# A change to a kernel

A Trainium2 kernel in raw Bass. Each change is traced through the code before it is run; then its result is given, and at the end why.

## The inputs

From the reference program:

~~~python
kernel_name = 'mk_seq_preln_d1_jaxref_r4_89ed1e'
_drawn_inputs = setup_inputs
def setup_inputs(seed: int=0):
    np.random.seed(seed)
    _w = jnp.asarray
    def _L0_attn_setup():
        import jax, jax.numpy as jnp
        import numpy as np
        ALPHA = 1.2
        A = 1.0
        BANDWIDTH = 1.0
        D_INTRINSIC = 2
        SPHERE_RADIUS = 1.0
        NUM_HEADS = 16
        HIDDEN = 256
        HEAD_DIM = HIDDEN // NUM_HEADS
        EPS = 1e-07
        def _l2norm(t):
            n = jnp.sqrt(jnp.sum(t * t, axis=-1, keepdims=True))
            return t / jnp.maximum(n, 1e-12)
        key = jax.random.key(seed)
        k1, k2, k3, k4, k5 = jax.random.split(key, 5)
        B, S = (2, 512)
        scale = 0.02
        return {'x': jax.random.normal(k1, (B, S, HIDDEN), dtype=jnp.float32), 'w_qkv': jax.random.normal(k2, (3 * HIDDEN, HIDDEN), dtype=jnp.float32) * scale, 'b_qkv': jnp.zeros((3 * HIDDEN,), dtype=jnp.float32), 'w_out': jax.random.normal(k3, (HIDDEN, HIDDEN), dtype=jnp.float32) * scale, 'b_out': jnp.zeros((HIDDEN,), dtype=jnp.float32)}
    _L0_attn_in = _L0_attn_setup()
    def _L0_ffn_setup():
        import jax, jax.numpy as jnp
        import numpy as np
        TOP_K = 2
        key = jax.random.key(seed)
        ks = jax.random.split(key, 8)
        B, S, D = (2, 512, 256)
        N_r, N_s = (16, 2)
        u = jax.random.normal(ks[0], (B, S, D), dtype=jnp.float32)
        centroids = jax.random.normal(ks[1], (N_r, D), dtype=jnp.float32)
        expert_biases = jnp.zeros((N_r,), dtype=jnp.float32)
        Wr = jax.random.normal(ks[2], (N_r, D, D), dtype=jnp.float32) * (1.0 / np.sqrt(D))
        br = jax.random.normal(ks[3], (N_r, D), dtype=jnp.float32) * 0.01
        Ws = jax.random.normal(ks[4], (N_s, D, D), dtype=jnp.float32) * (1.0 / np.sqrt(D))
        bs = jax.random.normal(ks[5], (N_s, D), dtype=jnp.float32) * 0.01
        return {'u': u, 'centroids': centroids, 'expert_biases': expert_biases, 'Wr': Wr, 'br': br, 'Ws': Ws, 'bs': bs}
    _L0_ffn_in = _L0_ffn_setup()
    _d = {'L0_attn_x': _L0_attn_in['x'], 'L0_attn_w_qkv': _L0_attn_in['w_qkv'], 'L0_attn_b_qkv': _L0_attn_in['b_qkv'], 'L0_attn_w_out': _L0_attn_in['w_out'], 'L0_attn_b_out': _L0_attn_in['b_out'], 'L0_ffn_centroids': _L0_ffn_in['centroids'], 'L0_ffn_expert_biases': _L0_ffn_in['expert_biases'], 'L0_ffn_Wr': _L0_ffn_in['Wr'], 'L0_ffn_br': _L0_ffn_in['br'], 'L0_ffn_Ws': _L0_ffn_in['Ws'], 'L0_ffn_bs': _L0_ffn_in['bs']}
    _x0 = _d['L0_attn_x']
    _d['L0_attn_x'] = jax.random.normal(jax.random.fold_in(jax.random.key(seed), 1), (2, 2048, 256), dtype=_x0.dtype)
    del _x0
    return _d
def setup_inputs(seed=0):
    import zlib
    import numpy as np
    out = dict(_drawn_inputs(seed))
    spreads = {'L0_attn_b_qkv': (0.0, 0.1),
     'L0_attn_b_out': (0.0, 0.1),
     'L0_ffn_expert_biases': (0.0, 0.8)}
    factors = {'L0_attn_w_qkv': 8.0, 'L0_ffn_br': 8.0, 'L0_ffn_bs': 8.0}
    for name, (base, spread) in spreads.items():
        noise = np.random.default_rng([zlib.crc32(name.encode()), seed]).standard_normal(out[name].shape)
        drawn = base * np.exp(spread * noise) if base else spread * noise
        out[name] = jnp.asarray(drawn.astype(out[name].dtype))
    for name, factor in factors.items():
        out[name] = (out[name] * factor).astype(out[name].dtype)
    return out
~~~

## The kernel

This version passes the check below. Parts that the changes do not touch are left out, as marked.

~~~python
import concourse.bass as bass
from concourse import mybir
from contextlib import ExitStack
def pre_ln_arccos_attention_moe_kernel(nc, x, w_qkv, b_qkv, w_out, b_out, centroids, expert_biases,
                                       Wr, br, Ws, bs, out):
    fp32 = mybir.dt.float32
    bf16 = mybir.dt.bfloat16
    i32 = mybir.dt.int32
    ALU = mybir.AluOpType
    ACT = mybir.ActivationFunctionType
    AX = mybir.AxisListType
    B, S, D = x.shape
    P = 128
    HD = 16
    H = D // HD
    NH = B * H
    KT = S // P
    BT = KT // 2
    NB = 2 * NH
    KC = D // P
    NR = Wr.shape[0]
    NS = Ws.shape[0]
    G = 4
    NG = B * S // (G * P)
    GPB = NG // B
# ... lines 26 to 33 left out
    qk_parts = nc.dram_tensor("qk_parts", (2, 3, NH, HD, S), bf16, kind="Internal").ap()
    head_out = nc.dram_tensor("head_out", (NH, 4, 32, 512), fp32, kind="Internal").ap()
    row_scale = nc.dram_tensor("row_scale", (NH, 4, 512), fp32, kind="Internal").ap()
    v_park = nc.dram_tensor("v_park", (KT, P, D), fp32, kind="Internal").ap()
    NE = NR + 1
    NC = (NE + 1) // 2
    NX = NR + NS
    expert_w = nc.dram_tensor("expert_w", (NC, P, KC, 2 * D), fp32, kind="Internal").ap()
    ctx = ExitStack()
    with ctx:
# ... lines 44 to 50 left out
        V = sb("V", [P, NH, KT, HD], fp32)
# ... lines 52 to 57 left out
        NBIAS = 4 * D + NR
        bias3 = sb("bias3", [3, NBIAS], bf16)
        ones3 = sb("ones3", [3, P], bf16)
# ... lines 61 to 68 left out
        identb = sb("identb", [P, P], bf16)
# ... lines 70 to 73 left out
        def carve(dims, dt=fp32, parts=P):
# ... lines 75 to 80 left out
            assert at[0] <= 2 * BT * S
# ... lines 82 to 88 left out
        psum = pb("psum", [P, 8, 512], fp32)
# ... lines 90 to 92 left out
        w_t = late[:, 0:KC * 3 * D].rearrange("p (k n) -> p k n", k=KC)
# ... lines 94 to 162 left out
        assert TURNS == 2
        def real(k, j):
            return not isinstance(k, int) or 0 <= 2 * G * k + j < NT
        def weight_piece(i):
            bank = banks[i % 2]
            if i < 6:
                return w_t[:, :, i * P:(i + 1) * P], bank[:, 0:KC * P].rearrange("p (k n) -> p k n", k=KC)
# ... lines 170 to 198 left out
        def store_parts(sp, k, m):
            hold(sp, pt0_ok, (2 * k + m) * G + G)
            hold(sp, pt1_ok, (2 * k + m) * G + G)
            for c in range(4):
                for p in range(3):
                    dst = qk_parts[c // 2, p, bass.ds((k // (GPB // 2)) * H + c % 2 * 8, 8), :,
                                   bass.ds((k % (GPB // 2)) * 2 * GT + m * GT, GT)]
                    sp.dma_start(dst, parts_t[m][:, p * 4 + c, :]).then_inc(parts_out[m], 16)
        with nc.Block() as block:
            @block.gpsimd
            def _(pool):
# ... lines 210 to 215 left out
                nc.gpsimd.memset(identb[:, :], 0.0).then_inc(made, 1)
                nc.gpsimd.memset(ones3[:, :], 1.0).then_inc(made, 1)
# ... lines 218 to 222 left out
                for m in (ident, identb):
# ... lines 224 to 257 left out
            def _(sp):
# ... lines 259 to 262 left out
                for a, b, src in ((0, 3 * D, b_qkv), (3 * D, 4 * D, b_out), (4 * D, NBIAS, expert_biases)):
                    sp.dma_start(bias_row[:, a:b], src.rearrange("(a n) -> a n", a=1)).then_inc(b_in, 16)
                for dst, src in ((wo_nat, w_out.rearrange("(c p) d -> p c d", p=P)), (cen_nat, centroids),
                                 (be_rows[0:NR, :], br), (be_rows[NR:NX, :], bs)):
                    sp.dma_start(dst, src).then_inc(e_in, 16)
                sp.wait_ge(bias_ok, 5)
                for i in range(3):
                    sp.dma_start(bias3[i:i + 1, :], bias_part[i]).then_inc(b3_in, 16)
# ... lines 271 to 273 left out
            def _(act):
                for i in range(0, 8, 2):
                    act.wait_ge(w_ps, i + 1)
                    dst, src = weight_piece(i)
                    nc.scalar.activation(dst, src, ACT.Copy).then_inc(w_sb[0], 1)
# ... lines 279 to 327 left out
            def _(dve):
# ... lines 329 to 395 left out
                for i in range(1, 8, 2):
                    dve.wait_ge(w_ps, i + 1)
                    dst, src = weight_piece(i)
                    nc.vector.tensor_copy(dst, src).then_inc(w_sb[1], 1)
# ... lines 400 to 405 left out
            def _(pe):
                pe.wait_ge(made, 11 + NR)
                pe.wait_ge(w_in, 16)
                for i in range(8):
# ... lines 410 to 413 left out
                    for kc in range(KC):
# ... lines 415 to 417 left out
                        elif i == 6:
# ... lines 419 to 436 left out
                def project(k, j):
# ... lines 438 to 443 left out
                    for dst, a, b, done in ((ps_qk[j % 2], 0, 2 * D, qk_ps), (ps_v[j % 2], 2 * D, 3 * D, v_ps)):
                        for c in range(KC):
                            mm = nc.tensor.matmul(dst, xn_t[j // G][:, c, q:q + P], w_t[:, c, a:b],
                                                  start=(c == 0), stop=(c == KC - 1))
                        mm.then_inc(done, 1)
                def parts_rows(k, j):
                    t = 2 * G * k + j
                    pe.wait_ge(low_ok, t + 1)
                    for half, (ok, ps) in enumerate(((pt0_ok, pt0_ps), (pt1_ok, pt1_ps))):
                        wait(pe, ok, t)
                        for b in range(8 * half, 8 + 4 * half):
                            mm = nc.tensor.transpose(ps_pt[half][:, (b - 8 * half) * P:(b - 8 * half + 1) * P],
                                                     parts[j % 4][:, b // 4, b % 4 * P:(b % 4 + 1) * P],
                                                     identb[:, :])
                        mm.then_inc(ps, 1)
# ... lines 459 to 464 left out
                slots(pe, slot)
                pe.wait_ge(b3_in, 48)
        nc.disable_value_cache = True
        ps_sum = banks[0]
        CW = 1024
        PER = S // CW
        ps_cos = [psum[:, 1 + 2 * b:3 + 2 * b, :].rearrange("p a b -> p (a b)") for b in range(2)]
        first = KC * 3 * D
        tk_x = late[:, first:first + D]
        tk_xt = late[:, first + D:first + 2 * D].rearrange("p (k n) -> p k n", k=KC)
        tk_qk = late[:, first + 2 * D:first + 4 * D]
        tk_rest = late[:, first + 4 * D:first + 6 * D]
        tk_parts = late[:, first + 6 * D:first + 9 * D].bitcast(bf16).rearrange("p (a n) -> p a n", a=3)
        tk_rows = late[:, first + 6 * D:first + 9 * D].bitcast(bf16).rearrange("p (a n) -> p a n", a=12)
        tk_v = late[:, first + 9 * D:first + 10 * D]
        assert first + 10 * D == NH // 2 * KT * HD
        late_v = late.rearrange("p (t h d) -> p t h d", t=KT, h=H)
        ps_tv = banks[5]
        ps_tqk = banks[6]
        tk_in = sem("tk_in")
        tk_xn = sem("tk_xn")
        tk_xt_ps = sem("tk_xt_ps")
        tk_xt_ok = sem("tk_xt_ok")
        tk_ps = sem("tk_ps")
        tk_raw = sem("tk_raw")
        tk_sq = sem("tk_sq")
        tk_qn = sem("tk_qn")
        tk_split = sem("tk_split")
        tk_low = sem("tk_low")
        tk_pt_ps = sem("tk_pt_ps")
        tk_pt_ok = sem("tk_pt_ok")
        tk_v_out = sem("tk_v_out")
        tk_out = sem("tk_out")
        tk_step = sem("tk_step")
        v_in = sem("v_in")
        TOKENS = KT
        cos_ps = sem("cos_ps")
        cos_ok = sem("cos_ok")
        square_ok = sem("square_ok")
        first_act = sem("first_act")
        first_pool = sem("first_pool")
        first_log = sem("first_log")
        log_ok = sem("log_ok")
        half_ok = sem("half_ok")
        sums_ok = sem("sums_ok")
        atan_ok = sem("atan_ok")
        log2_ok = sem("log2_ok")
        score_ok = sem("score_ok")
        nc_ok = sem("nc_ok")
        vp_ok = sem("vp_ok")
        sum_ps = sem("sum_ps")
        sum_ok = sem("sum_ok")
        head_stored = sem("head_stored")
# ... lines 518 to 524 stand in the diff
        assert at[0] <= BT * S
        w_ring = [room[:, i * 1024:(i + 1) * 1024].rearrange("p (k n) -> p k n", k=KC) for i in range(3)]
        side_den, side_nrow, side_scl = (room[0:4 * H, i * 512:(i + 1) * 512] for i in range(3))
        side_raw = room[:, 3072:3584].rearrange("p (c n) -> p c n", c=KC)
        side_scale = room[:, 3584:4096].rearrange("p (c n) -> p c n", c=KC)
        side_u = room[:, 3584:4096].rearrange("p (a d) -> p a d", a=2)
        ps_side = banks[5:7]
        ps_misc = banks[7]
        e_nat = rows2
        e_other = u2_t[:, :, :, :].rearrange("p h c n -> p (h c n)").rearrange("p (k n) -> p k n", k=KC)
        e_t = e_other
        cut = [0]
        def small(*dims):
            n = 2
            for d in dims:
                n *= d
            v = small2[:, cut[0]:cut[0] + n]
            cut[0] += n
            return v.rearrange("p (a d) -> p a d", a=2) if dims else v
        s_stat, s_mean = small(6), small(2)
        s_log, s_inv, s_tmp = small(), small(), small()
        s_top, s_sum, s_max = small(), small(), small()
        s_exp, s_eq, s_first, s_left = small(NR), small(NR), small(NR), small(NR)
        NQ = 2 * H + 1
        tk_stat, tk_mean = small2[:, 0:6], small2[:, 6:8]
        tk_sum, tk_inv, tk_tmp = (small2[:, 8 + i * NQ:8 + (i + 1) * NQ] for i in range(3))
        MAGIC = float(0x5f3759df)
        CHUNKS = {2: (0, 4), 3: (4, NC)}
        def halves(m):
            return [(c, h) for c in range(*CHUNKS.get(m, (0, 0))) for h in range(2)]
        en_in = sem("en_in")
        en_sum = sem("en_sum")
        et_ps = sem("et_ps")
        et_ok = sem("et_ok")
        et_out = sem("et_out")
        side_sums = sem("side_sums")
        side_scl_ok = sem("side_scl_ok")
        side_scl_out = sem("side_scl_out")
        side_in = sem("side_in")
        side_attn = sem("side_attn")
        side_y = sem("side_y")
        side_var = sem("side_var")
        side_inv = sem("side_inv")
        side_u_ok = sem("side_u_ok")
        side_u_ps = sem("side_u_ps")
        side_ut = sem("side_ut")
        side_l_ps = sem("side_l_ps")
        side_log = sem("side_log")
        side_l_ok = sem("side_l_ok")
        side_exp = sem("side_exp")
        side_gate = sem("side_gate")
        side_g_ps = sem("side_g_ps")
        side_gt = sem("side_gt")
# ... lines 578 to 588 left out
        def summed(m, beside, piece):
            return beside == "tail" and m in (0, 3) and piece == 1
# ... lines 591 to 599 left out
        assert at[0] <= BT * S
# ... lines 601 to 665 left out
        assert NS == 2 and NR % 4 == 0 and WEIGHTS < SIDE and NR == TOKENS
        def periods(engine, emit):
            for m in range(4):
                emit(0, m, "weights" if m == 3 else "")
            with engine.Fori(1, WEIGHTS - 1) as k:
                for m in range(4):
                    emit(k, m, "weights")
            for m in range(4):
                emit(WEIGHTS - 1, m, "weights")
            with engine.Fori(WEIGHTS, SIDE) as k:
                for m in range(4):
                    emit(k, m, "")
            for m in range(4):
                emit(SIDE, m, "tail")
            with engine.Fori(SIDE + 1, LAST) as k:
                for m in range(4):
                    emit(k, m, "tail")
            for m in range(4):
                emit(LAST, m, "tail")
        def expert(k, m):
            return 0 if isinstance(k, int) and k == 0 else 4 * (k - 1) + m + 1
        def has(k, m):
            return not (isinstance(k, int) and 4 * k + m >= NB)
        def new_token(k, m):
            return not (isinstance(k, int) and (expert(k, m) >= TOKENS or (k == 0 and m < 3)))
        def old_token(k, m):
            return not (isinstance(k, int) and k == 0)
        def starts(k, m):
            return isinstance(k, int) and k == SIDE and m == 0
        def ends(k, m):
            return isinstance(k, int) and 4 * k + m == NB - 1
        with nc.Block() as block:
            @block.sync
            def _(sp):
                def side_chunk(k, c):
                    if c >= 3 or not isinstance(k, int) or k > SIDE:
                        hold(sp, side_e_ok, (k - SIDE) * 2 * NE + (4 * (c - 2) if c >= 3 else (-6, -2, 0)[c]))
                    wide = D if c == NC - 1 else 2 * D
                    sp.dma_start(w_ring[c % 3][:, :, 0:wide], expert_w[c, :, :, 0:wide]).then_inc(side_w[c % 3], 16)
                def side_rows(k):
                    t2 = k - SIDE
                    if not isinstance(k, int) or k > SIDE:
# ... lines 708 to 718 left out
                def side_before(k, m):
                    if m == 0 and isinstance(k, int) and k == SIDE:
                        sp.wait_ge(head_stored, H * 16)
                        sp.wait_ge(et_out, NE * 16)
                        for dst, r in ((side_den, HD), (side_nrow, HD + 1)):
                            sp.dma_start(dst, head_out[0:H, :, r, :].rearrange("h j s -> (h j) s")
# ... lines 725 to 740 left out
                def side_store(k):
                    hold(sp, side_e_ok, (k - SIDE + 1) * 2 * NE)
                    sp.dma_start(out_rows[bass.ds((k - SIDE) * 2 * P, 2 * P), :].rearrange(
# ... lines 744 to 750 left out
                def load_token(t):
                    sp.dma_start(tk_x, x_rows[bass.ds((KT + t) * P, P), :]).then_inc(tk_in, 16)
                def token_after(k, m):
                    t = expert(k, m)
                    if old_token(k, m):
                        hold(sp, tk_pt_ok, t * 2)
                        for c in range(4):
                            for p in range(3):
                                sp.dma_start(qk_parts[c // 2, p, H + c % 2 * 8:H + c % 2 * 8 + 8, :, bass.ds((t - 1) * P, P)],
                                             tk_rows[:, p * 4 + c, :]).then_inc(tk_out, 16)
                    if new_token(k, m):
# ... lines 762 to 769 left out
                def emit(k, m, beside):
                    n = 4 * k + m
                    if beside == "tail":
                        side_before(k, m)
                    if beside == "weights":
                        if isinstance(k, int) and k == 0:
                            for e, dst in enumerate((e_nat[:, :, :], e_other)):
                                sp.dma_start(dst, Ws[e].rearrange("(c p) d -> p c d", p=P)).then_inc(en_in, 16)
# ... lines 778 to 780 left out
                    if beside == "weights" and not old_token(k, m) and new_token(k, m):
                        load_token(0)
                    if ends(k, m):
# ... lines 784 to 787 left out
                        for dst, row in sum_rows:
                            for own, q in sum_halves:
                                sp.dma_start(dst[own:own + 4 * (H - 1), :],
# ... lines 791 to 804 left out
                    else:
# ... lines 806 to 809 left out
                        if ends(k, m):
                            for dst, row in sum_rows:
                                for own, q in sum_halves:
                                    sp.dma_start(dst[own + 4 * (H - 1):own + 4 * H, :], evac[row:P:32, q]).then_inc(t_sums, 16)
                            sp.dma_start(raw[P - HD:P, KC - 1, :], evac[0:HD, :]).then_inc(raw_in, 16)
                    if beside == "weights":
                        hold(sp, et_ok, expert(k, m) + 1)
                        if isinstance(k, int) and k == 0:
                            dst = expert_w[NC - 1, :, :, 0:D]
                        else:
                            dst = expert_w[bass.ds(2 * (k - 1) + m // 2, 1), :, :, m % 2 * D:(m % 2 + 1) * D].rearrange(
                                "o p k n -> (o p) k n")
                        sp.dma_start(dst, e_t).then_inc(et_out, 16)
                    if beside == "weights":
                        token_after(k, m)
                    if beside == "tail" and not ends(k, m):
# ... lines 826 to 834 left out
            def _(pe):
                def cosines(dst, m, i, q0, n):
                    buf = m // 2 % 2
                    keys = (m % 2 * BT + i) * P
                    return nc.tensor.matmul(dst, stacks[:, 1, buf, keys:keys + P],
                                            stacks[:, 0, buf, q0:q0 + n], start=True, stop=True)
                def pieces(m, i, first):
                    for j in range(PER):
                        wait(pe, cos_ok, first + j - 1)
                        for q in range(0, CW, 512):
                            mm = cosines(ps_cos[j % 2][:, q:q + 512], m, i, j * CW + q, 512)
                        mm.then_inc(cos_ps, 1)
# ... lines 847 to 850 left out
                def add(k, m, i):
                    piece = [a <= i < b for a, b in (LAST_PIECES if ends(k, m) else EXP_PIECES)].index(True)
                    pe.wait_ge(vp_ok, (4 * k + m) * len(EXP_PIECES) + piece + 1)
                    if m % 2 == 0 and i == 0:
                        wait(pe, sum_ok, 2 * k + m // 2)
                    for j in range(4):
                        mm = nc.tensor.matmul(ps_sum[32 * j:32 * j + 32, :], vp[:, i, :],
                                              X[:, m % 2, i, j * 512:(j + 1) * 512],
                                              start=(m % 2 == 0 and i == 0), stop=(m % 2 == 1 and i == BT - 1),
                                              tile_position=(0, 32 * j))
                    mm.then_inc(sum_ps, 1)
                def side_chunk(k, c, h):
                    if h == 0:
                        pe.wait_ge(side_w[c % 3], ((k - SIDE) * 3 + c // 3 + 1) * 16)
                    wide = D if c == NC - 1 else 2 * D
                    wait(pe, side_e_ok, (k - SIDE) * 2 * NE + (4 * c + 2 * h - 2 if c else h - 1))
                    dst = ps_side[h][:, 0:wide]
                    for kc in range(KC):
                        mm = nc.tensor.matmul(dst, u2_t[:, h, kc, :], w_ring[c % 3][:, kc, 0:wide],
                                              start=(kc == 0), stop=(kc == KC - 1 and wide == 2 * D))
                    if wide == D:
                        mm = nc.tensor.matmul(dst, gate2_t[:, h, :], be_rows[:, :], start=False, stop=True)
                    mm.then_inc(side_e_ps, 1)
                def side_work(k, m):
                    t2 = k - SIDE
                    if m == 0:
                        pe.wait_ge(side_attn, t2 + 1)
                        for h in range(2):
                            dst = ps_misc[:, h * D:(h + 1) * D]
                            for c in range(KC):
                                nc.tensor.matmul(dst, side_raw[:, c, h * P:(h + 1) * P], wo_t[:, c, :],
                                                 start=(c == 0), stop=False)
                            mm = nc.tensor.matmul(dst, ones3[:, :], bias3[:, 3 * D:4 * D], start=False, stop=True)
                        mm.then_inc(side_y, 1)
                    if m == 1:
                        pe.wait_ge(side_u_ok, (t2 + 1) * 2)
                        for h in range(2):
                            for c in range(KC):
                                mm = nc.tensor.transpose(ps_misc[:, (h * KC + c) * P:(h * KC + c + 1) * P],
                                                         side_u[:, h, c * P:(c + 1) * P], ident[:, :])
                        mm.then_inc(side_u_ps, 1)
                        pe.wait_ge(side_ut, t2 + 1)
                        for h in range(2):
                            dst = ps_misc[:, h * NR:(h + 1) * NR]
                            for c in range(KC):
                                nc.tensor.matmul(dst, u2_t[:, h, c, :], cen_t[:, c, :], start=(c == 0), stop=False)
                            mm = nc.tensor.matmul(dst, ones3[:, :], bias3[:, 4 * D:NBIAS], start=False, stop=True)
                        mm.then_inc(side_l_ps, 1)
                    if m == 2:
                        pe.wait_ge(side_gate, t2 + 1)
                        for h in range(2):
                            mm = nc.tensor.transpose(ps_misc[0:NX, h * P:(h + 1) * P], gate2[:, h, :], ident[:, :])
# ... lines 903 to 934 stand in the diff
                    else:
                        pe.wait_ge(en_in, (expert(k, m) + 2) * 16)
                    for kc in range(KC):
                        for oc in range(KC):
                            mm = nc.tensor.transpose(ps_misc[:, (kc * KC + oc) * P:(kc * KC + oc + 1) * P],
                                                     e_nat[:, oc, kc * P:(kc + 1) * P], ident[:, :])
                    mm.then_inc(et_ps, 1)
                def emit(k, m, beside):
                    todo = halves(m) if beside == "tail" else []
                    if ends(k, m):
                        side_work(k, m)
                        for c, h in todo:
                            side_chunk(k, c, h)
                        todo = []
                    if m % 2 == 0 and has(k, m + 2):
                        pe.wait_ge(stack_in, (2 * k + m // 2 + 2) * LOADS)
                    if has(k, m + 1):
                        mult(k, m + 1, 0)
                    for i in range(BT):
                        add(k, m, i)
                    if has(k, m + 1):
                        for i in range(1, BT):
                            mult(k, m + 1, i)
                    if has(k, m + 2):
                        clip(k, m + 2, 0)
                    if beside == "tail" and not starts(k, m) and not ends(k, m):
                        side_work(k, m)
# ... lines 962 to 971 stand in the diff
                        side_chunk(k, c, h)
                    if beside == "weights":
                        weights(k, m)
                    if starts(k, m):
                        side_work(k, m)
                pe.wait_ge(stack_in, 2 * LOADS)
                for i in range(BT):
                    clip(0, 0, i)
                for i in range(EARLY):
                    clip(0, 1, i)
                for i in range(BT):
                    mult(0, 0, i)
                for i in range(EARLY, BT):
                    clip(0, 1, i)
                periods(pe, emit)
            @block.vector
            def _(dve):
                def clip(k, m, i):
                    n = 4 * k + m
                    first = clips(n, i) - PER
                    wait(dve, sum_ps, (n - 2) * BT + i + 1)
                    for j in range(PER):
                        dve.wait_ge(cos_ps, first + j + 1)
                        nc.vector.tensor_scalar(X[:, m % 2, i, j * CW:(j + 1) * CW], ps_cos[j % 2],
                                                -CLIP, CLIP, ALU.max, ALU.min).then_inc(cos_ok, 1)
                def mult(k, m, i):
                    n = 4 * k + m
                    first = mults(n, i) - PER
                    for piece, (a, b) in enumerate(HALF_PIECES):
                        if i == a:
                            dve.wait_ge(half_ok, n * len(HALF_PIECES) + piece + 1)
                    for j in range(PER):
                        dve.wait_ge(cos_ps, first + j + 1)
                        part = X[:, m % 2, i, j * CW:(j + 1) * CW]
                        nc.vector.tensor_tensor(part, ps_cos[j % 2], part, ALU.mult).then_inc(cos_ok, 1)
                def values(k, m, piece, beside):
                    n = 4 * k + m
                    a, b = (LAST_PIECES if ends(k, m) else EXP_PIECES)[piece]
                    dve.wait_ge(score_ok, n * len(EXP_PIECES) + piece + 1)
                    if not ends(k, m) and summed(m, beside, piece):
                        dve.sem_inc(sums_ok, 1)
                    elif not ends(k, m):
                        nc.vector.reduce_sum(ncol[:, a:b], X[:, m % 2, a:b, :], AX.X).then_inc(sums_ok, 1)
                        dve.wait_ge(sums_ok, n * len(EXP_PIECES) + piece + 1)
                    wait(dve, sum_ps, (n - 1) * BT + b)
                    nc.vector.reciprocal(vp[:, a:b, HD:HD + 1].rearrange("p t o -> p (t o)"), ncol[:, a:b]).then_inc(nc_ok, 1)
                    dve.wait_ge(nc_ok, n * len(EXP_PIECES) + piece + 1)
                    if beside == "tail":
                        dve.wait_ge(v_in, 16)
                        own_v = late_v[:, m % 2 * BT + a:m % 2 * BT + b, bass.ds(2 * (k - SIDE) + m // 2, 1), :].rearrange(
                            "p t o d -> p t (o d)")
                    else:
# ... lines 1024 to 1037 left out
                def side_residual(k):
                    t2 = k - SIDE
# ... lines 1040 to 1050 left out
                def side_normal(k):
                    t2 = k - SIDE
# ... lines 1053 to 1071 left out
                def side_choose(k):
                    t2 = k - SIDE
# ... lines 1074 to 1091 left out
                def side_gather(k, c, h):
                    t2 = k - SIDE
                    dve.wait_ge(side_e_ps, t2 * 2 * NC + 2 * c + h + 1)
                    if c == NC - 1:
                        nc.vector.tensor_tensor(rows2[:, h, :], ps_side[h][:, 0:D], rows2[:, h, :],
                                                ALU.add).then_inc(side_e_ok, 1)
                        return
                    for e in (2 * c, 2 * c + 1):
                        nc.vector.scalar_tensor_tensor(rows2[:, h, :], ps_side[h][:, e % 2 * D:(e % 2 + 1) * D],
                                                       gate2[:, h, e:e + 1], rows2[:, h, :],
                                                       ALU.mult, ALU.add).then_inc(side_e_ok, 1)
                        dve.wait_ge(side_e_ok, t2 * 2 * NE + 4 * c + 2 * h + e % 2 + 1)
                def side_work(k, m):
                    if m == 0:
                        side_residual(k)
                    if m == 1:
                        side_normal(k)
                    if m == 2:
                        side_choose(k)
                TOKEN_STEPS, FEWER = 19, 1
                taken = [0]
                def tie(ins, apart=False):
                    taken[0] = taken[0] + 1
                    ins.then_inc(tk_step, 1)
                    if apart:
                        hold(dve, tk_step, taken[0])
                    else:
                        dve.wait_ge(tk_step, taken[0])
                def token_norms(k, m):
                    t = expert(k, m)
                    before, now = old_token(k, m), new_token(k, m)
                    taken[0] = t * TOKEN_STEPS - FEWER if before else 0
                    if now:
                        dve.wait_ge(tk_in, (t + 1) * 16)
                        tie(nc.vector.bn_stats(tk_stat, tk_x), True)
                        tie(nc.vector.bn_aggr(tk_mean, tk_stat))
                        tie(nc.vector.tensor_scalar(tk_sum[:, 2 * H:NQ], tk_mean[:, 1:2], LN_EPS, None, ALU.add))
                    if before:
                        dve.wait_ge(tk_sq, t)
                        tie(nc.vector.reduce_sum(tk_sum[:, 0:2 * H], tk_rest.rearrange("p (h d) -> p h d", d=HD), AX.X))
                    a, b = 0 if before else 2 * H, NQ if now else 2 * H
                    own, inv, tmp = tk_sum[:, a:b], tk_inv[:, a:b], tk_tmp[:, a:b]
                    tie(nc.vector.tensor_scalar_max(own, own, TINY * TINY))
                    tie(nc.vector.tensor_single_scalar(tmp.bitcast(i32), own.bitcast(i32), 1, ALU.logical_shift_right))
                    tie(nc.vector.tensor_scalar(inv.bitcast(i32), tmp.bitcast(i32), -1.0, MAGIC, ALU.mult, ALU.add))
                    for _ in range(3):
                        tie(nc.vector.tensor_tensor(tmp, inv, inv, ALU.mult))
                        tie(nc.vector.tensor_tensor(tmp, tmp, own, ALU.mult))
                        tie(nc.vector.tensor_scalar(tmp, tmp, -0.5, 1.5, ALU.mult, ALU.add))
                        tie(nc.vector.tensor_tensor(inv, inv, tmp, ALU.mult))
                    if before:
                        nc.vector.tensor_tensor(tk_qk.rearrange("p (h d) -> p h d", d=HD),
                                                tk_qk.rearrange("p (h d) -> p h d", d=HD),
                                                tk_inv[:, 0:2 * H].unsqueeze(2).broadcast_to([P, 2 * H, HD]),
                                                ALU.mult).then_inc(tk_qn, 1)
# ... lines 1147 to 1163 stand in the diff
                        return
                    dve.wait_ge(tk_ps, t + 1)
                    wait(dve, tk_low, t)
                    nc.vector.tensor_copy(tk_qk, ps_tqk).then_inc(tk_raw, 1)
                    wait(dve, tk_v_out, t * 16)
                    nc.vector.tensor_copy(tk_v, ps_tv[:, D:2 * D]).then_inc(tk_raw, 1)
                def weights(k, m):
                    shared = isinstance(k, int) and k == 0
                    if shared:
                        dve.wait_ge(en_in, 32)
                        nc.vector.tensor_tensor(e_nat[:, :, :], e_nat[:, :, :], e_other, ALU.add).then_inc(en_sum, 1)
                    dve.wait_ge(et_ps, expert(k, m) + 1)
                    wait(dve, et_out, expert(k, m) * 16)
                    nc.vector.tensor_scalar(e_t, ps_misc.rearrange("p (k n) -> p k n", k=KC),
                                            1.0 / NS if shared else 1.0, None, ALU.mult).then_inc(et_ok, 1)
                def emit(k, m, beside):
                    todo = halves(m) if beside == "tail" else []
                    if ends(k, m):
                        for c, h in todo:
                            side_gather(k, c, h)
                        todo = []
                    for piece in range(len(LAST_PIECES if ends(k, m) else EXP_PIECES)):
                        values(k, m, piece, beside)
                    if has(k, m + 1):
                        for i in range(BT):
                            mult(k, m + 1, i)
                    if m % 2 == 1:
                        head = 2 * k + m // 2
                        dve.wait_ge(sum_ps, (head + 1) * KT)
                        wait(dve, head_stored, head * 16)
                        nc.vector.tensor_copy(evac[:, :], ps_sum).then_inc(sum_ok, 1)
                    if beside == "tail" and not starts(k, m):
                        if m == 0:
                            steps[0] = SCALE_STEPS + (k - SIDE) * PAIR_STEPS
                        side_work(k, m)
                    if starts(k, m):
                        side_scales()
                        assert steps[0] == SCALE_STEPS
                    if beside == "weights":
                        token_norms(k, m)
# ... lines 1204 to 1211 stand in the diff
                            side_gather(k, c, h)
                    for c, h in todo[BT:]:
                        side_gather(k, c, h)
                    if beside == "weights":
                        weights(k, m)
                    if starts(k, m):
                        side_work(k, m)
                    if beside == "tail" and m == 3 and isinstance(k, int) and k == SIDE:
                        assert steps[0] == SCALE_STEPS + PAIR_STEPS
                for i in range(BT):
                    clip(0, 0, i)
                for m in range(2):
                    dve.wait_ge(parts_out[m], TURNS * 192 + 1)
                for i in range(EARLY):
                    clip(0, 1, i)
                for i in range(BT):
                    mult(0, 0, i)
                for i in range(EARLY, BT):
                    clip(0, 1, i)
                periods(dve, emit)
            @block.gpsimd
            def _(pool):
                def square(k, m, i):
                    pool.wait_ge(cos_ok, clips(4 * k + m, i))
                    own = X[:, m % 2, i, :]
                    nc.gpsimd.tensor_tensor(own, own, own, ALU.mult).then_inc(square_ok, 1)
                def token_parts(t):
                    hold(pool, tk_qn, t)
                    hold(pool, tk_out, (t - 1) * 192 + 1)
                    nc.gpsimd.tensor_copy(tk_parts[:, 0, :], tk_qk).then_inc(tk_split, 1)
                    hold(pool, tk_split, 3 * t - 2)
                    nc.gpsimd.tensor_tensor(tk_rest, tk_qk, tk_parts[:, 0, :], ALU.subtract).then_inc(tk_split, 1)
                    hold(pool, tk_split, 3 * t - 1)
                    nc.gpsimd.tensor_copy(tk_parts[:, 1, :], tk_rest).then_inc(tk_split, 1)
                    hold(pool, tk_split, 3 * t)
                    nc.gpsimd.tensor_tensor(tk_parts[:, 2, :], tk_rest, tk_parts[:, 1, :], ALU.subtract).then_inc(tk_low, 1)
                def emit(k, m, beside):
                    if beside == "weights" and old_token(k, m):
                        token_parts(expert(k, m))
                    if has(k, m + 2):
                        for i in range(BT):
                            square(k, m + 2, i)
                    if beside == "weights" and new_token(k, m):
                        t = expert(k, m)
                        pool.wait_ge(tk_raw, t * 2 + 1)
                        nc.gpsimd.tensor_tensor(tk_rest, tk_qk, tk_qk, ALU.mult).then_inc(tk_sq, 1)
                for i in POOL_FIRST:
                    pool.wait_ge(cos_ok, clips(0, i))
                    own = X[:, 0, i, :]
                    nc.gpsimd.tensor_tensor(own, own, own, ALU.mult).then_inc(first_pool, 1)
                for i in range(BT):
                    square(0, 1, i)
                periods(pool, emit)
            @block.scalar
            def _(act):
# ... lines 1267 to 1289 left out
                def scores(k, m, beside):
# ... lines 1291 to 1304 left out
                    for piece, (a, b) in enumerate(EXP_PIECES):
                        if summed(m, beside, piece):
# ... lines 1307 to 1314 left out
                def emit(k, m, beside):
                    scores(k, m, beside)
                    if beside == "tail" and m == 1:
                        act.wait_ge(side_var, (k - SIDE + 1) * 2)
                        nc.scalar.activation(s_log, s_mean[:, :, 1], ACT.Ln, bias=eps_c).then_inc(side_log, 1)
                        act.wait_ge(side_log, k - SIDE + 1)
                        nc.scalar.activation(s_inv, s_log, ACT.Exp, scale=-0.5).then_inc(side_inv, 1)
                    if beside == "tail" and m == 2:
                        act.wait_ge(side_l_ok, k - SIDE + 1)
# ... lines 1324 to 1382 left out
        with nc.Block() as block:
# ... lines 1384 to 1415 left out
            def _(sp):
# ... lines 1417 to 1428 left out
                for i, part in enumerate((0, 1, 2, 0, 1, 0)):
# ... lines 1430 to 1436 left out
                sp.wait_ge(side_out, KT // 2 * 16)
# ... lines 1438 to 1454 left out
            def _(pe):
# ... lines 1456 to 1458 left out
                for c in range(KC):
                    for a in range(2):
                        mm = nc.tensor.matmul(ps_scale[c][:, a * 256:(a + 1) * 256], sel[:, 2 * c + a, :], scl,
                                              start=True, stop=True)
                    mm.then_inc(sb_ps, 1)
                pe.wait_ge(t_in, NC * 16)
                def y(k, j):
# ... lines 1466 to 1468 left out
                    for c in range(KC):
                        mm = nc.tensor.matmul(ps_y[:, 0:D], attn[:, c, j * P:(j + 1) * P], wo_t[:, c, :],
                                              start=(c == 0), stop=(c == KC - 1))
                    mm.then_inc(y_ps, 1)
                def u_rows(k, j):
# ... lines 1474 to 1476 left out
                    for c in range(KC):
                        mm = nc.tensor.transpose(ps_u[:, c * P:(c + 1) * P], u[:, c * P:(c + 1) * P], ident[:, :])
                    mm.then_inc(u_ps, 1)
                def logits(k, j):
# ... lines 1481 to 1485 left out
                    nc.tensor.matmul(ps_l, ones3[:, :], bias3[:, 4 * D:NBIAS], start=False, stop=True).then_inc(l_ps, 1)
                def gates(k, j):
# ... lines 1488 to 1490 left out
                    nc.tensor.transpose(ps_gt[0:6 * NX, 0:P], gate_p[j % 2].rearrange("p a e -> p (a e)"),
                                        identb[:, :]).then_inc(g_ps, 1)
                def experts(k, j, c):
                    wait(pe, e_ok, (k * G + j) * STEPS + (-4, -2, -1, 2, 4, 6, 8, 10, 12)[c])
                    wide = 2 * D if c < NR // 2 else D
                    dst = ps_e[c % 3][:, 0:wide]
                    for kc in range(KC):
                        mm = nc.tensor.matmul(dst, u_t[j % 2][:, kc, :], we_t[c][:, kc, :],
                                              start=(kc == 0), stop=(kc == KC - 1 and wide == 2 * D))
                    if wide == D:
                        pe.wait_ge(gt_ok, k * G + j + 1)
                        pe.wait_ge(be_in, 96)
                        mm = nc.tensor.matmul(dst, gate_t[j % 2], be_stack, start=False, stop=True)
                    mm.then_inc(e_ps, 1)
# ... lines 1505 to 1689 left out
def kernel(**inputs):
# ... lines 1691 to 1700 left out
    for i, (shape, dtype) in enumerate(_OUTS):
# ... lines 1702 to 1706 left out
~~~

## The check

Each version is built for the chip and then run in the instruction-level simulator with its race detector on. The run must end, and the outputs must be finite and agree with the reference within bounds. A version can fail by a data race, a semaphore race, a deadlock, NaN or inf, wrong values, a read of memory that it has not written, or a refusal by the build. The simulator fills memory that was never written with NaN and refuses most reads of bytes that still belong to an earlier tile.

## Change 1, to the kernel above

~~~diff
--- before.py
+++ after.py
@@ -518,7 +518,7 @@
         LOADS = 11 * 16
         LAST = NB // 4 - 1
         SIDE = (LAST + 1) // 2
-        assert B == 2 and LAST + 1 - SIDE == KT // 2
+        assert KC == 2 and B == 2 and LAST + 1 - SIDE == KT // 2
         room = V[:, 0:H, :, :].rearrange("p a b c -> p (a b c)")
         at[0] = 0
         we_t = [carve([KC, D if c == NC - 1 else 2 * D]) for c in range(NC)]
@@ -903,32 +903,41 @@
                         mm.then_inc(side_g_ps, 1)
                     if m == 3:
                         pe.wait_ge(side_gt, t2 + 1)
-                def token_rows(k, m):
+                def token_step(k, m, i):
                     t = expert(k, m)
-                    if old_token(k, m):
-                        pe.wait_ge(tk_low, t)
-                        for half, dst in enumerate((ps_tqk.bitcast(bf16), ps_tv[:, D:2 * D].bitcast(bf16))):
-                            for b in range(8 * half, 8 + 4 * half):
-                                mm = nc.tensor.transpose(dst[:, (b - 8 * half) * P:(b - 8 * half + 1) * P],
-                                                         tk_parts[:, b // 4, b % 4 * P:(b % 4 + 1) * P], identb[:, :])
-                            mm.then_inc(tk_pt_ps, 1)
-                    if new_token(k, m):
+                    before, now = old_token(k, m), new_token(k, m)
+                    if now and i == 2:
                         pe.wait_ge(tk_xn, t + 1)
                         for c in range(KC):
                             mm = nc.tensor.transpose(ps_tv[:, c * P:(c + 1) * P], tk_x[:, c * P:(c + 1) * P], ident[:, :])
                         mm.then_inc(tk_xt_ps, 1)
-                def token_project(k, m):
-                    t = expert(k, m)
-                    if not new_token(k, m):
-                        return
-                    pe.wait_ge(tk_xt_ok, t + 1)
-                    if old_token(k, m):
-                        pe.wait_ge(tk_pt_ok, t * 2)
-                    for dst, a, b in ((ps_tqk, 0, 2 * D), (ps_tv[:, D:2 * D], 2 * D, 3 * D)):
+                    if before and i in (3, 4):
+                        half = i - 3
+                        if half == 0:
+                            pe.wait_ge(tk_low, t)
+                        elif now:
+                            pe.wait_ge(tk_xt_ok, t + 1)
+                        dst = (ps_tqk.bitcast(bf16), ps_tv[:, D:2 * D].bitcast(bf16))[half]
+                        for b in range(8 * half, 8 + 4 * half):
+                            mm = nc.tensor.transpose(dst[:, (b - 8 * half) * P:(b - 8 * half + 1) * P],
+                                                     tk_parts[:, b // 4, b % 4 * P:(b % 4 + 1) * P], identb[:, :])
+                        mm.then_inc(tk_pt_ps, 1)
+                    if now and i == 5:
+                        pe.wait_ge(tk_xt_ok, t + 1)
+                        if before:
+                            pe.wait_ge(tk_pt_ok, t * 2 - 1)
+                        nc.tensor.matmul(ps_tqk, tk_xt[:, 0, :], w_t[:, 0, 0:2 * D], start=True, stop=False)
+                    if now and i == 6:
+                        nc.tensor.matmul(ps_tqk, tk_xt[:, 1, :], w_t[:, 1, 0:2 * D], start=False, stop=False)
+                        nc.tensor.matmul(ps_tqk, ones3[:, :], bias3[:, 0:2 * D], start=False, stop=True)
+                    if now and i == 7:
+                        if before:
+                            pe.wait_ge(tk_pt_ok, t * 2)
+                        dst = ps_tv[:, D:2 * D]
                         for c in range(KC):
-                            nc.tensor.matmul(dst, tk_xt[:, c, :], w_t[:, c, a:b], start=(c == 0), stop=False)
-                        mm = nc.tensor.matmul(dst, ones3[:, :], bias3[:, a:b], start=False, stop=True)
-                    mm.then_inc(tk_ps, 1)
+                            nc.tensor.matmul(dst, tk_xt[:, c, :], w_t[:, c, 2 * D:3 * D], start=(c == 0), stop=False)
+                        mm = nc.tensor.matmul(dst, ones3[:, :], bias3[:, 2 * D:3 * D], start=False, stop=True)
+                        mm.then_inc(tk_ps, 1)
                 def weights(k, m):
                     if isinstance(k, int) and k == 0:
                         pe.wait_ge(en_sum, 1)
@@ -962,10 +971,8 @@
                     for i in range(BT):
                         if i and has(k, m + 2):
                             clip(k, m + 2, i)
-                        if beside == "weights" and i == 3:
-                            token_rows(k, m)
-                        if beside == "weights" and i == 6:
-                            token_project(k, m)
+                        if beside == "weights":
+                            token_step(k, m, i)
                         for c, h in todo[i:i + 1]:
                             side_chunk(k, c, h)
                     for c, h in todo[BT:]:
@@ -1147,17 +1154,19 @@
                     if now:
                         nc.vector.tensor_scalar(tk_x, tk_x, tk_mean[:, 0:1], tk_inv[:, 2 * H:NQ], ALU.subtract,
                                                 ALU.mult).then_inc(tk_xn, 1)
-                def token_rows(k, m):
+                def token_rows(k, m, i):
                     t = expert(k, m)
-                    if old_token(k, m):
-                        dve.wait_ge(tk_pt_ps, t * 2)
-                        for half, src in enumerate((ps_tqk.bitcast(bf16), ps_tv[:, D:2 * D].bitcast(bf16))):
-                            n = 8 - 4 * half
-                            nc.vector.tensor_copy(tk_rows[:, 8 * half:8 * half + n, :],
-                                                  src.rearrange("p (c n) -> p c n", c=n)).then_inc(tk_pt_ok, 1)
-                    if new_token(k, m):
+                    if i == 3 and new_token(k, m):
                         dve.wait_ge(tk_xt_ps, t + 1)
                         nc.vector.tensor_copy(tk_xt, ps_tv[:, 0:D].rearrange("p (k n) -> p k n", k=KC)).then_inc(tk_xt_ok, 1)
+                    if i in (4, 5) and old_token(k, m):
+                        half = i - 4
+                        if half == 0:
+                            dve.wait_ge(tk_pt_ps, t * 2)
+                        src = (ps_tqk.bitcast(bf16), ps_tv[:, D:2 * D].bitcast(bf16))[half]
+                        n = 8 - 4 * half
+                        nc.vector.tensor_copy(tk_rows[:, 8 * half:8 * half + n, :],
+                                              src.rearrange("p (c n) -> p c n", c=n)).then_inc(tk_pt_ok, 1)
                 def token_raw(k, m):
                     t = expert(k, m)
                     if not new_token(k, m):
@@ -1204,8 +1213,8 @@
                     for i in range(BT):
                         if has(k, m + 2):
                             clip(k, m + 2, i)
-                        if beside == "weights" and i == 4:
-                            token_rows(k, m)
+                        if beside == "weights":
+                            token_rows(k, m, i)
                         if beside == "weights" and i == 7:
                             token_raw(k, m)
                         for c, h in todo[i:i + 1]:
~~~

### Trace

1. The hunks in order.
- Hunk 1: the assert gains `KC == 2`.
- Hunk 2 (TensorE): `token_rows` and `token_project` merge into `token_step(k, m, i)`. Slot 2 holds the fp32 transposes into `ps_tv[:, 0:D]` (bank 5). Slot 3 holds eight bf16 transposes into `ps_tqk` (bank 6). Slot 4 holds four bf16 transposes into `ps_tv[:, D:2*D]` (bank 5). Slots 5 and 6 hold the q/k projection into bank 6, and slot 7 the v projection into bank 5. Semaphores: `tk_xn`, `tk_xt_ps`, `tk_low`, `tk_xt_ok`, `tk_pt_ps`, `tk_pt_ok`, `tk_ps`.
- Hunk 3: the TensorE loop calls `token_step` at every `i`.
- Hunk 4 (VectorE): `token_rows(k, m, i)` copies `tk_xt` at slot 3 and the `tk_rows` halves at slots 4 and 5.
- Hunk 5: the VectorE loop calls it at every `i`; `token_raw` stays at slot 7.

2. Numbers. D = 256 and P = 128 give KC = 2, so the assert holds. KT = 16 and BT = 8, so slots 2 to 7 all run. PER = 2 and WEIGHTS − 1 is the period with t = 13..16. At (0,3), t = 0, with `now` only. For t = 1..15 both flags hold. At t = 16, `expert >= TOKENS` leaves `before` only. Increment counts per token are unchanged: `tk_pt_ps` 2, `tk_pt_ok` 2, and the others 1. After token t, `tk_pt_ps` = `tk_pt_ok` = 2t and `tk_xt_ok` = `tk_ps` = t+1.

3. Do the matmuls still compute the same sums? Bank 6 gets `c=0` with `start=True`, then `c=1` and the bias, as in the old loop. Between slots 5 and 6 TensorE runs only `clip`, whose cosines go to `ps_cos` (banks 1–4). `todo` is empty for "weights". The Trainium skill, PSUM page, states that a first matmul clears written-bits only in its own bank, so the split group survives. `tk_ps` rides on the last v matmul. The same page states that matmuls complete in program order, so that increment also covers the bank-6 group. Operands and shapes match the old code.

4. Deadlock through `cos_ps`/`cos_ok`? TensorE piece index g waits `cos_ok >= g-1`, assuming `clip` (left out) passes the same `first` as VectorE's. So TensorE `clip(i)` needs VectorE `clip(i-1)` done, and VectorE `clip(i)` needs TensorE `clip(i)` done. The chain for one token:
- TensorE slot 2 waits `tk_xn`, posted in `token_norms` before VectorE's loop. `token_norms` waits on `tk_in` and `tk_sq`, both produced in the previous period.
- TensorE slot 3 waits `tk_low >= t`. GpSimd's `token_parts` needs `tk_qn` and `tk_out`, both earlier, and runs first in its `emit`.
- VectorE slot 3 waits `tk_xt_ps` from TensorE slot 2.
- TensorE slot 4 runs `clip(4)`, needing VectorE `clip(3)`, then waits `tk_xt_ok`, given by VectorE slot 3.
- VectorE slot 4 runs `clip(4)`, then waits `tk_pt_ps >= 2t`, given by TensorE slot 4. That needs nothing from VectorE beyond slot 3.
- TensorE slot 5 needs VectorE `clip(4)` and `tk_pt_ok >= 2t-1`, both from VectorE slot 4.
- TensorE slot 7 needs `tk_pt_ok >= 2t`, from VectorE slot 5.
- VectorE slot 7 needs `tk_ps` from TensorE slot 7.
Every wait points backwards, so there is no cycle.

5. Bank 5, slot 2 write: is the previous token's read of `ps_tv[:, D:2*D]` in `token_raw` finished? TensorE waits `tk_xn >= t+1`, which VectorE posts later in its stream. There is also an explicit chain for t ≥ 1. The SP lines that gate `load_token` are left out. `token_norms` ties each step with `tk_step`, and TensorE has passed `cos_ok` waits posted by VectorE instructions after `token_raw`. The PSUM page gives VectorE's queue as strict FIFO, with increments firing at completion. The old code placed this same transpose behind the same `tk_xn` wait, one slot later. The slot-2 position still follows the `mult` and `clip` waits on `cos_ok` of this period. The order holds.

6. Bank 5, slot 4 write against VectorE's read of `ps_tv[:, 0:D]` at slot 3. The columns differ but the bank is the same, which collides on this chip. `elif now: pe.wait_ge(tk_xt_ok, t + 1)` closes it. For t = 5 the wait is for 6, posted by that copy. At t = 16 there is no slot-2 token work on TensorE and no slot-3 token work on VectorE. The last bank-5 reader is then token 15's `token_raw` v copy, which precedes the `tk_qn` increment on VectorE. That increment leads to `tk_low >= 16`, waited on at slot 3.

7. Bank 6, slot 3 write against the previous `tensor_copy(tk_qk, ps_tqk)`. GpSimd waited `tk_raw >= 2(t-1)+1` in the previous period, before it produced `tk_low` = t. TensorE waits for that value, so the read was done.

8. `tk_rows` aliases `tk_parts`. VectorE's half-0 copy writes rows 0–7, which are parts 0 and 1 in bytes. Does it overwrite input that TensorE still reads? Slot 3 reads parts 0–1 and slot 4 reads part 2. The wait `dve.wait_ge(tk_pt_ps, t * 2)` at half 0 demands both groups. For t = 1 that is 2, and for t = 16 it is 32. Half 1 at slot 5 has no wait of its own, but it follows that wait in VectorE's stream, so rows 8–11 and bank 5 are ready.

9. Bank 6, slot 5 write against the half-0 copy. `tk_pt_ok >= 2t-1` is the new value. With t = 1 it is 1, from the half-0 copy, and with t = 15 it is 29. Could the half-1 increment meet it instead? Both come from VectorE in order, and the half-0 copy sits a whole `clip(5)` ahead of half 1. The value 2t−1 is reached only by half 0. At t = 0 there is no wait. That bank's earlier use is in the first block, and the old slot-6 code had the same exposure, with many `cos_ok` waits in between.

10. Bank 5 during slots 5–7. VectorE reads it at slot 5 while TensorE writes only bank 6 and banks 1–4. The slot-7 v write waits `tk_pt_ok >= 2t`, and `tk_xt_ok` was waited at slot 5. `token_raw` reads both banks after `tk_ps >= t+1`.

11. `tk_xt` is rewritten at VectorE slot 3 of token t+1. Its readers, slots 5–7 of token t, are covered by `dve.wait_ge(tk_ps, t + 1)` in `token_raw`. `tk_x` is read at slot 2, now earlier. The wait before the reload is in lines left out. The SP `hold(sp, tk_pt_ok, t * 2)` still comes after both copies. It also now follows the `tk_xt` copy and so the slot-2 transposes. In the old code those came after it, so the new order is tighter. At t = 0 `tk_xt_ok` still counts as before.

12. Weighing. No certain fault was found, and counts and arithmetic are unchanged. The riskiest new access is the slot-4 transpose into bank 5 beside VectorE's `tk_xt` read, closed by `pe.wait_ge(tk_xt_ok, t + 1)`. Next is the slot-5 write to bank 6, closed by `pe.wait_ge(tk_pt_ok, t * 2 - 1)`. The remaining risk lies in the SP lines left out. The version is expected to pass.

Verdict before the run: it passes the check (chance of passing: 88 in 100).

### Result

The version passed the check.

## Why change 1 passed

A near version failed with a data race:

~~~text
PsumBankConflict: PSUM bank conflict (core 0): PE WRITE(psum) and the earlier DVE READ(psum) both use PSUM bank 5, partitions 0-31, and nothing orders them: the earlier instruction is DVE instruction #446 and engine PE is only synchronized with DVE instructions through #445.
Prior Instruction I-14938 : DVE TensorCopy wait:S[tk_xt_ps]>=R[DVE_tmp_14935] out=[dt.float32@V_set+5888:[[8192, 128], [1, 256]]] in=[dt.float32@psum_set+2560:[[4096, 128], [1, 256]]]  update:S[tk_xt_ok]++1
[cut]
~~~

From that version to this one:

~~~diff
--- before.py
+++ after.py
@@ -916,4 +916,6 @@
                         if half == 0:
                             pe.wait_ge(tk_low, t)
+                        elif now:
+                            pe.wait_ge(tk_xt_ok, t + 1)
                         dst = (ps_tqk.bitcast(bf16), ps_tv[:, D:2 * D].bitcast(bf16))[half]
                         for b in range(8 * half, 8 + 4 * half):
~~~

The weakest place is TensorE slot 4 of `token_step`. There four bf16 transposes write `ps_tv[:, D:2 * D]`, while VectorE's slot-3 copy into `tk_xt` reads `ps_tv[:, 0:D]`. The columns are disjoint, but both lie in `ps_tv = banks[5]`. The rule comes from the Trainium skill, PSUM — Partial Sum Buffer: two engines on one bank and 32-partition quadrant collide even at different addresses, colliding reads return wrong data, and the guard must go by bank. The message likewise names the bank and the 32 partitions, not the columns.

The line that keeps it right is `elif now: pe.wait_ge(tk_xt_ok, t + 1)`. The near version lacks only those two lines. Its message names bank 5 and prior instruction I-14938, a copy that waits on `tk_xt_ps`, reads 256 fp32 at `psum_set+2560` (5 × 512) and increments `tk_xt_ok`: the `tk_xt` copy. TensorE was synchronized only through #445, likely the last `cos_ok` increment of VectorE's `clip` at slot 3, just ahead of the copy, #446. The write is cut from the message, but between the added wait and slot 5's own wait on `tk_xt_ok` only the slot-4 transposes write bank 5.

The kernel before the change needed no such wait: all token transposes came first, and the copy stood behind `dve.wait_ge(tk_pt_ps, t * 2)`. A run on the chip: not run.

The trace in hindsight. The forecast was right; step 6 decided it, naming the wait whose absence failed the near version.

Step 4 is false in "`tk_in` and `tk_sq`, both produced in the previous period" for the first token: at (0,3) SP calls `load_token(0)` in that same `emit`. No cycle follows.

Step 5's "explicit chain for t ≥ 1" and step 9's "many `cos_ok` waits" are not false, but neither names a line.

Step 11 is false in "In the old code those came after it" as far as the transposes go. The old fp32 transposes stood in TensorE slot 3, ahead of `clip(4)`, and VectorE posted `tk_pt_ok` only after its own `clip(4)` had waited on `cos_ps`, so they were already done. Only the `tk_xt` copy came later. The verdict does not rest on it. Steps 4 (TensorE's `clip`), 5, 9 (t = 0) and 11 (the reload of `tk_x`) rested on left-out lines or on the old code, and step 2 assumed WEIGHTS. The pass settles these for the simulator only.

To carry over. When TensorE writes and VectorE or ScalarE reads into parts of one PSUM tile are reordered or spread over loop slots, list every access per bank, not per column range. For each write, find the wait that shows the last reader of that bank done, on that reader's semaphore or through a chain from it.
